# A change to a kernel

A Trainium2 kernel in Tile for eight cores. Each change is traced through the code before it is run; then its result is given, and at the end why.

## The inputs

From the reference program:

~~~python
kernel_name = 'mk_decoder_postln_d1_seqx_r8_6c7853'
~~~

The reference program's inputs, by name, type and shape, before any split over the cores:

~~~text
x: bfloat16 [32, 64, 256]
ctx_512: bfloat16 [32, 64, 64]
L0_attn_Wq: bfloat16 [256, 256]
L0_attn_bq: bfloat16 [256]
L0_attn_Wk: bfloat16 [256, 256]
L0_attn_bk: bfloat16 [256]
L0_attn_Wv: bfloat16 [256, 256]
L0_attn_bv: bfloat16 [256]
L0_attn_Wo: bfloat16 [256, 256]
L0_attn_bo: bfloat16 [256]
L0_attn_alibi_slopes: bfloat16 [16]
L0_ffn_gate_w: bfloat16 [64, 256]
L0_ffn_w_gate_up: bfloat16 [64, 352, 256]
L0_ffn_w_down: bfloat16 [64, 256, 176]
L0_ffn_ws_gate_up: bfloat16 [704, 256]
L0_ffn_ws_down: bfloat16 [256, 352]
~~~

## The kernel

This version passes the check below.

~~~python
import numpy as np
import concourse.bass as bass
from concourse import mybir
from concourse.kernels.custom_comms import mesh
BF = mybir.dt.bfloat16
F16 = mybir.dt.float16
F32 = mybir.dt.float32
ALU = mybir.AluOpType
AF = mybir.ActivationFunctionType
AX = mybir.AxisListType
C = 64
CAP = 64
NEG = -30000.0
def input_shard_spec():
    ax = ("core_a", "core_b", "hbm")
    return {
        "x": (ax, None, None),
        "ctx_512": (ax, None, None),
        "L0_ffn_w_gate_up": (ax, None, None),
        "L0_ffn_w_down": (ax, None, None),
    }
def bc(ap, axis, n):
    u = ap.unsqueeze(axis)
    shape = list(u.shape)
    shape[axis] = n
    return u.broadcast_to(shape)
def np_bf16(a):
    import ml_dtypes
    return np.asarray(a, dtype=np.float32).astype(ml_dtypes.bfloat16)
def kernel(tc, ins, outs):
    nc = tc.nc
    G = [list(range(8))]
    V, S, PL, PE = nc.vector, nc.scalar, nc.gpsimd, nc.tensor
    p = np.arange(128)
    ident_np = np.eye(128)
    tri_np = (p[:, None] < p[None, :]).astype(np.float32)
    causal_np = np.where((p[:, None] % 64) >= np.arange(64)[None, :], 0.0, NEG).astype(np.float16)
    kmask_np = (p[:, None] // 8 % 4 == np.arange(4)[None, :]).astype(np.float32)
    pos = np.tile(np.arange(64), 4)
    posr_np = np.zeros((128, 256))
    posr_np[0], posr_np[1], posr_np[2] = 1.0, pos, -pos
    aug = np.zeros((128, 2, 4, 4, 32), np.float32)
    aug[2, 0, :, :, 17] = 1.0
    aug[1, 1, :, :, 16] = 1.0
    import ml_dtypes
    words = np.concatenate([
        np_bf16(ident_np).view(np.uint16), np_bf16(tri_np).view(np.uint16), causal_np.view(np.uint16),
        np_bf16(posr_np).view(np.uint16), kmask_np.view(np.uint16).reshape(128, 8)], 1)
    ctab = nc.inline_tensor(np.ascontiguousarray(words).view(ml_dtypes.bfloat16), name="ctab")
    rtab = nc.inline_tensor(np_bf16(aug.reshape(128, 1024)), name="rtab")
    sel_np = (np.arange(64)[:, None, None] % 32 == np.arange(8)[None, :, None]) * np.ones((64, 8, 64))
    stab = nc.inline_tensor(np_bf16(sel_np.reshape(64, 512)), name="stab")
    with tc.sbuf_pool(name="sb", bufs=1) as sb, tc.sbuf_pool(name="wk", bufs=2) as wk, \
            tc.psum_pool(name="ps", bufs=6) as ps, tc.psum_pool(name="pa", bufs=1) as pa:
        def T(shape, dt, name, tag=None):
            return sb.tile(shape, dt, name=name, tag=tag or name)
        def PS(shape, dt, name):
            return ps.tile(shape, dt, name=name, tag="ps")
        def zero(eng, ap):
            eng.memset(ap, 0.0)
        xflat = ins["x"][:].rearrange("b s d -> (b s) d")
        dum = T([128, 8], F32, "dum")
        augt = T([128, 2, 4, 128], BF, "augt")
        WqP = T([128, 2, 2, 512], BF, "WqP", tag="QT")
        V.memset(dum[:], 0.0)
        x_tm = T([128, 2, 256], BF, "x_tm")
        nc.scalar.dma_start(out=x_tm[:], in_=xflat.rearrange("(t p) d -> p t d", p=128))
        WT = {n: T([128, 2, 256], BF, n + "T") for n in ("Wq", "Wk", "Wv", "Wo")}
        for n in ("Wq", "Wk", "Wv", "Wo"):
            nc.sync.dma_start_transpose(out=WT[n][:], in_=ins["L0_attn_" + n][:, :])
        ct = T([128, 584], BF, "ct")
        nc.scalar.dma_start(out=ct[:], in_=ctab[:, :])
        ident, tri = ct[:, 0:128], ct[:, 128:256]
        cmt = ct[:, 256:320].bitcast(F16)
        posr = ct[:, 320:576]
        cft = ct[:, 576:584].bitcast(F32)
        nc.scalar.dma_start(out=augt[:].rearrange("p a g c -> p (a g c)"), in_=rtab[:, :])
        S.activation(dum[:, 0:1], dum[:, 1:2], AF.Tanh)
        bia = T([1, 5, 256], BF, "bia")
        for i, n in enumerate(("bq", "bk", "bv", "bo")):
            PL.dma_start(out=bia[:, i, :], in_=ins["L0_attn_" + n][:].rearrange("(o c) -> o c", o=1))
        PL.dma_start(out=bia[:, 4, 0:16], in_=ins["L0_attn_alibi_slopes"][:].rearrange("(o h) -> o h", o=1))
        ctx_dup = T([128, 4, 64], BF, "ctx_dup")
        cb2 = ins["ctx_512"][:].rearrange("b s d -> s b d")
        PL.dma_start(out=ctx_dup[0:64], in_=cb2)
        PL.dma_start(out=ctx_dup[64:128], in_=cb2)
        sel = T([64, 8, 64], BF, "sel")
        PL.dma_start(out=sel[:], in_=stab[:, :].rearrange("p (h k) -> p h k", h=8))
        gT = T([128, 2, 64], BF, "gT")
        nc.sync.dma_start_transpose(out=gT[:], in_=ins["L0_ffn_gate_w"][:, :])
        wsT = T([128, 2, 704], BF, "wsT")
        nc.sync.dma_start_transpose(out=wsT[:], in_=ins["L0_ffn_ws_gate_up"][:, :])
        wgT = T([128, 2, 2816], BF, "wgT")
        nc.sync.dma_start_transpose(out=wgT[:], in_=ins["L0_ffn_w_gate_up"][:].rearrange("e f h -> (e f) h"))
        wd_flat = ins["L0_ffn_w_down"][:].rearrange("e h f -> (e h f)")
        wd_rows = ins["L0_ffn_w_down"][:].rearrange("e h f -> (e h) f")
        wsd = T([128, 3, 256], BF, "wsd")
        for m, c0 in enumerate((0, 128, 224)):
            nc.sync.dma_start_transpose(out=wsd[:, m:m + 1, :], in_=ins["L0_ffn_ws_down"][:, c0:c0 + 128])
        wd1 = T([128, 1, 2048], BF, "wd1")
        nc.sync.dma_start_transpose(out=wd1[:], in_=wd_rows[:, 0:128])
        wd2e = T([128, 1, 1792], BF, "wd2e")
        nc.sync.dma_start_transpose(
            out=wd2e[:], in_=wd_flat[112:112 + 1792 * 176].rearrange("(r f) -> r f", f=176)[:, 0:128])
        wd2o = T([128, 1, 2048], BF, "wd2o")
        nc.sync.dma_start_transpose(out=wd2o[:], in_=wd_rows[:, 48:176])
        engs = mybir.EngineType
        with tc.manual_schedule(engines={engs.PE, engs.Activation, engs.DVE, engs.Pool}):
            zero(V, WqP[:].rearrange("p w k c -> p (w k c)").bitcast(F32))
            V_bd = T([128, 4, 8, 34], BF, "V_bd")
            zero(PL, V_bd[:].rearrange("p b m c -> p (b m c)").bitcast(F32))
            bvt = T([128, 2, 256], BF, "bvt")
            zero(PL, bvt[:].rearrange("p a c -> p (a c)").bitcast(F32))
            ctx_bd = T([128, 4, 8, 18], BF, "ctx_bd")
            zero(PL, ctx_bd[:].rearrange("p b m c -> p (b m c)").bitcast(F32))
            for tl, c in ((V_bd, 32), (ctx_bd, 16)):
                PL.memset(tl[0:64, :, :, c:c + 1], 1.0)
                PL.memset(tl[64:128, :, :, c + 1:c + 2], 1.0)
            mhalf = T([128, 2], F32, "mhalf")
            PL.memset(mhalf[:], -0.5)
            onesm = T([128, 128], BF, "onesm")
            PL.memset(onesm[:], 1.0)
            lg = T([128, 2, 66], F32, "lg")
            SENT = -3.0e38
            PL.memset(lg[:, :, 64:66], SENT)
            a16 = lambda i: augt[0:1, i].rearrange("p g (i c) -> p i g c", i=4)
            qkT = [T([128, 4, 256], BF, f"qkT{w}") for w in range(2)]
            xT = T([128, 2, 256], BF, "xT")
            xTp = PS([128, 2, 256], BF, "xTp")
            for t in range(2):
                for kt in range(2):
                    PE.transpose(xTp[:, kt, t * 128:(t + 1) * 128], x_tm[:, t, kt * 128:(kt + 1) * 128], ident)
            V.tensor_copy(xT[:], xTp[:])
            for w, n in enumerate(("Wq", "Wk")):
                for kt in range(2):
                    V.tensor_copy(
                        WqP[:, w, kt, :].rearrange("p (g i c) -> p g i c", g=4, i=4)[:, :, :, 0:16],
                        WT[n][:, kt, :].rearrange("p (i g c) -> p g i c", i=4, g=4))
                V.tensor_copy(a16(w)[:, :, :, 0:16], bia[:, w, :].rearrange("p (i g c) -> p i g c", i=4, g=4))
                V.tensor_copy(a16(w)[:, :, :, 16 + w], bia[:, 4, 0:16].rearrange("p (i g) -> p i g", i=4))
            V.tensor_copy(bvt[0:1], bia[:, 2:4, :])
            for w, n in enumerate(("Wq", "Wk")):
                for half in range(2):
                    pq = PS([128, 2, 256], F32, "pq")
                    for gg in range(2):
                        g = half * 2 + gg
                        for kt in range(2):
                            PE.matmul(pq[:, gg, :], lhsT=WqP[:, w, kt, g * 128:(g + 1) * 128], rhs=xT[:, kt, :],
                                      start=(kt == 0), stop=False)
                        PE.matmul(pq[:, gg, :], lhsT=augt[:, w, g, :], rhs=posr, start=False, stop=True)
                    if half == 0:
                        V.tensor_copy(qkT[w][:, 0:2, :], pq[:])
                    else:
                        S.copy(qkT[w][:, 2:4, :], pq[:])
            qT, kT = qkT
            Sb = [PS([128, 2, 4, 64], F32, f"S{i}") for i in range(4)]
            th = T([128, 2, 16, 64], F16, "th", tag="A0")
            for t in range(2):
                for g in range(4):
                    for bb in range(2):
                        b = 2 * t + bb
                        for i in range(4):
                            PE.matmul(Sb[i][bb * 64:bb * 64 + 64, t, g, :],
                                      lhsT=qT[32 * i:32 * i + 18, g, b * 64:(b + 1) * 64],
                                      rhs=kT[32 * i:32 * i + 18, g, b * 64:(b + 1) * 64],
                                      start=True, stop=True, skip_group_check=True)
                for i in range(4):
                    S.activation(th[:, t, 4 * i:4 * i + 4, :], Sb[i][:, t], AF.Tanh, scale=1.0 / 120.0)
            ctx_rep = T([128, 2, 8, 4, 8], BF, "ctx_rep")
            for t in range(2):
                for bb in range(2):
                    PL.tensor_copy(ctx_rep[bb * 64:bb * 64 + 64, t],
                                   bc(ctx_dup[bb * 64:bb * 64 + 64, 2 * t + bb, :].rearrange("p (g d) -> p g d", g=8), 2, 4))
            PL.tensor_copy(ctx_bd[0:64, :, :, 0:8], ctx_dup[0:64].rearrange("p b (g d) -> p b g d", g=8))
            PL.tensor_copy(ctx_bd[64:128, :, :, 8:16], ctx_dup[64:128].rearrange("p b (g d) -> p b g d", g=8))
            pv = PS([128, 4, 128], F32, "pv")
            for b in range(4):
                for h2 in range(2):
                    for kt in range(2):
                        PE.matmul(pv[h2 * 64:h2 * 64 + 64, b, :], lhsT=xT[:, kt, b * 64:(b + 1) * 64],
                                  rhs=WT["Wv"][:, kt, :].rearrange("p (m h c) -> p m h c", m=8, h=2)[:, :, h2, :],
                                  start=(kt == 0), stop=False, skip_group_check=True)
                    PE.matmul(pv[h2 * 64:h2 * 64 + 64, b, :], lhsT=posr[:, 0:64],
                              rhs=bvt[:, 0, :].rearrange("p (m h c) -> p m h c", m=8, h=2)[:, :, h2, :],
                              start=False, stop=True, skip_group_check=True)
            pvv = pv[:].rearrange("p b (m c) -> p b m c", m=8)
            S.copy(V_bd[0:64, :, :, 0:16], pvv[0:64])
            S.copy(V_bd[64:128, :, :, 16:32], pvv[64:128])
            pc = PS([128, 2, 2, 128], BF, "pc")
            for t in range(2):
                for hh in range(2):
                    PE.transpose(pc[:, t, hh, :], ctx_rep[:, t].rearrange("p g r d -> p (g r d)")[:, hh * 128:(hh + 1) * 128], ident)
            ctxT = T([128, 2, 2, 128], BF, "ctxT")
            S.copy(ctxT[:], pc[:])
            km = T([128, 2, 2, 4, 128], BF, "km")
            def make_km():
                for h in range(4):
                    V.tensor_scalar(km[:, :, :, h].rearrange("p t h c -> p (t h) c"),
                                    ctxT[:].rearrange("p t h c -> p (t h) c"), cft[:, h:h + 1], None, op0=ALU.mult)
            thm = T([128, 2, 16, 64], F16, "thm", tag="A1")
            mf = T([128, 2, 16, 32], F16, "mf")
            mx = T([128, 2, 16], F32, "mx")
            ths = T([128, 2, 16, 64], F16, "ths", tag="A2")
            Pm = T([128, 2, 16, 64], BF, "Pm", tag="A3")
            oTs = T([128, 2, 256], BF, "oTs")
            x1 = T([128, 2, 256], F32, "x1")
            x1b = T([128, 2, 256], BF, "x1b")
            x1T = T([128, 2, 256], BF, "x1T")
            r2 = T([128, 2, 256], F32, "r2")
            x2 = T([128, 2, 256], F32, "x2")
            x2b = T([128, 2, 256], BF, "x2b")
            x2l = T([128, 2, 256], BF, "x2l")
            x2T = T([128, 2, 256], BF, "x2T")
            t8 = T([128, 2, 8], F32, "t8")
            nm = T([128, 2], F32, "nm")
            ex = T([128, 2, 64], F32, "ex")
            Z = T([128, 2], F32, "Z")
            rep = T([128, 2, 66], F32, "rep")
            mask = T([128, 2, 64], BF, "mask")
            PL.memset(t8[:, :, :], SENT)
            iot = T([128, 2, C, 8], BF, "iot")
            PL.iota(iot[:], pattern=[[0, 2], [1, C], [0, 8]], base=1, channel_multiplier=0, allow_small_or_imprecise_dtypes=True)
            def ln_stats(r, nm_, t):
                st = T([128, 6], F32, f"{nm_}st{t}")
                mv = T([128, 2], F32, f"{nm_}mv{t}")
                ve = T([128, 1], F32, f"{nm_}ve{t}")
                rstd = T([128, 1], F32, f"{nm_}rstd{t}")
                V.bn_stats(st[:], r)
                V.bn_aggr(mv[:], st[:])
                V.tensor_scalar(ve[:], mv[:, 1:2], 1e-5, None, op0=ALU.add)
                PL.tensor_tensor(rstd[:], ve[:], mhalf[:, 0:1], op=ALU.pow)
                return mv, rstd
            def ln_apply(r, st, nm_, t, out_bf, out_f32=None):
                mv, rstd = st
                V.tensor_scalar(out_bf, r, mv[:, 0:1], rstd[:], op0=ALU.subtract, op1=ALU.mult)
                if out_f32 is not None:
                    nb = T([128, 1], F32, f"{nm_}nb{t}")
                    V.scalar_tensor_tensor(nb[:], mv[:, 0:1], -1.0, rstd[:], op0=ALU.mult, op1=ALU.mult)
                    S.activation(out_f32, r, AF.Identity, bias=nb[:], scale=rstd[:])
            nmxs = [T([128, 4, 32], BF, f"nmx{t}") for t in range(2)]
            for t in range(2):
                zero(PL, nmxs[t][:].rearrange("p i c -> p (i c)").bitcast(F32))
            def chain(t):
                V.tensor_tensor(thm[:, t], th[:, t], bc(cmt, 1, 16), op=ALU.add)
                V.tensor_tensor(mf[:, t], thm[:, t, :, 0:32], thm[:, t, :, 32:64], op=ALU.max)
                V.tensor_tensor(mf[:, t, :, 0:16], mf[:, t, :, 0:16], mf[:, t, :, 16:32], op=ALU.max)
                V.tensor_reduce(mx[:, t], mf[:, t, :, 0:16], axis=AX.X, op=ALU.max)
                V.tensor_tensor(ths[:, t], thm[:, t], bc(mx[:, t], 2, 64), op=ALU.subtract)
                S.activation(Pm[:, t], ths[:, t], AF.Exp, scale=30.0)
                yield
                pt = PS([128, 8, 128], BF, "pt")
                for m in range(8):
                    PE.transpose(pt[:, m, :], Pm[:, t, 2 * m:2 * m + 2, :].rearrange("p h k -> p (h k)"), ident)
                PT = wk.tile([128, 8, 128], BF, name="PT", tag="PT")
                V.tensor_copy(PT[:], pt[:])
                yield
                po = PS([128, 8, 34], F32, "po")
                for m in range(8):
                    for bb in range(2):
                        PE.matmul(po[bb * 64:bb * 64 + 64, m, :], lhsT=PT[:, m, bb * 64:bb * 64 + 64],
                                  rhs=V_bd[:, 2 * t + bb, m, :], start=True, stop=True, skip_group_check=True)
                rs = wk.tile([128, 8, 2], F32, name="rs", tag="rs")
                V.reciprocal(rs[:], po[:, :, 32:34])
                ob = wk.tile([128, 256], BF, name="ob", tag="ob")
                V.tensor_tensor(ob[:].rearrange("p (m h d) -> p m h d", m=8, h=2),
                                po[:, :, 0:32].rearrange("p m (h d) -> p m h d", h=2), bc(rs[:], 3, 16), op=ALU.mult)
                yield
                wo = PS([128, 256], F32, "wo")
                PE.matmul(wo[:], lhsT=ident, rhs=x_tm[:, t], start=True, stop=False)
                PE.matmul(wo[:], lhsT=posr[:, 0:128], rhs=bvt[:, 1, :], start=False, stop=False)
                pot = PS([128, 2, 128], BF, "pot")
                for kt in range(2):
                    PE.transpose(pot[:, kt, :], ob[:, kt * 128:(kt + 1) * 128], ident)
                V.tensor_copy(oTs[:, :, t * 128:(t + 1) * 128], pot[:])
                yield
                for kt in range(2):
                    PE.matmul(wo[:], lhsT=oTs[:, kt, t * 128:(t + 1) * 128], rhs=WT["Wo"][:, kt, :],
                              start=False, stop=(kt == 1))
                st = ln_stats(wo[:], "l1", t)
                yield
                ln_apply(wo[:], st, "l1", t, x1b[:, t], x1[:, t])
                x1Tp = PS([128, 2, 128], BF, "x1Tp")
                for hh in range(2):
                    PE.transpose(x1Tp[:, hh, :], x1b[:, t, hh * 128:(hh + 1) * 128], ident)
                V.tensor_copy(x1T[:, :, t * 128:(t + 1) * 128], x1Tp[:])
                yield
                nmx = nmxs[t]
                Px = T([128, 32, 64], BF, f"Px{t}", tag=f"Y{t}")
                pss = []
                for i in range(4):
                    if t == 1 and i >= 2:
                        pp = pa.tile([128, 2, 4, 64], F32, name=f"pss{t}{i}", tag=f"acc{i - 2}")
                    else:
                        pp = PS([128, 2, 4, 64], F32, "pss")
                    pss.append(pp)
                for hh in range(2):
                    for bb in range(2):
                        for i in range(4):
                            PE.matmul(pss[i][bb * 64:bb * 64 + 64, hh],
                                      lhsT=x1T[32 * i:32 * i + 32, hh, t * 128 + bb * 64:t * 128 + bb * 64 + 64],
                                      rhs=km[32 * i:32 * i + 32, t, hh, :, bb * 64:bb * 64 + 64],
                                      start=(hh == 0), stop=False, skip_group_check=True)
                PXT = T([128, 16, 128], BF, f"PXT{t}", tag=f"Y{2 + t}")
                flat = [p_[:].rearrange("p h r k -> p (h r) k") for p_ in pss]
                for hf in range(2):
                    for i in (2 * hf, 2 * hf + 1):
                        V.tensor_reduce(nmx[:, i, 0:8], flat[i], axis=AX.X, op=ALU.max, negate=True)
                    pnm = PS([64, 128], BF, "pnm")
                    PE.transpose(pnm[:], nmx[:, 2 * hf:2 * hf + 2, :].rearrange("p i c -> p (i c)"), ident)
                    yield
                    nmT = T([64, 128], BF, f"nmT{t}{hf}")
                    V.tensor_copy(nmT[:], pnm[:])
                    for i2 in range(2):
                        PE.matmul(flat[2 * hf + i2], lhsT=nmT[32 * i2:32 * i2 + 8, :], rhs=sel[32 * i2:32 * i2 + 8],
                                  start=False, stop=True, skip_group_check=True)
                    for i in (2 * hf, 2 * hf + 1):
                        S.activation(Px[:, i * 8:i * 8 + 8], flat[i], AF.Exp, scale=float(1.0 / np.sqrt(8.0)))
                yield
                for hf in range(2):
                    pt = PS([128, 8, 128], BF, "ptx")
                    for m in range(8):
                        PE.transpose(pt[:, m, :], Px[:, 16 * hf + 2 * m:16 * hf + 2 * m + 2, :].rearrange("p h k -> p (h k)"), ident)
                    if hf == 0:
                        V.tensor_copy(PXT[:, 8 * hf:8 * hf + 8], pt[:])
                    else:
                        S.copy(PXT[:, 8 * hf:8 * hf + 8], pt[:])
                    yield
                pox = PS([128, 16, 18], F32, "pox")
                for m in range(16):
                    i, hh, rp = m // 4, m // 2 % 2, m % 2
                    for bb in range(2):
                        PE.matmul(pox[bb * 64:bb * 64 + 64, hh * 8 + i * 2 + rp, :], lhsT=PXT[:, m, bb * 64:bb * 64 + 64],
                                  rhs=ctx_bd[:, 2 * t + bb, hh * 4 + i, :], start=True, stop=True, skip_group_check=True)
                rx = wk.tile([128, 16, 2], F32, name="rx", tag="rx")
                V.reciprocal(rx[:], pox[:, :, 16:18])
                xo = wk.tile([128, 256], F32, name="xo", tag="xo")
                V.tensor_tensor(xo[:].rearrange("p (m h d) -> p m h d", m=16, h=2),
                                pox[:, :, 0:16].rearrange("p m (h d) -> p m h d", h=2), bc(rx[:], 3, 8), op=ALU.mult)
                V.tensor_tensor(r2[:, t], xo[:], x1[:, t], op=ALU.add)
                st = ln_stats(r2[:, t], "l2", t)
                yield
                ln_apply(r2[:, t], st, "l2", t, x2b[:, t], x2[:, t])
                x2Tp = PS([128, 2, 128], BF, "x2Tp")
                for hh in range(2):
                    PE.transpose(x2Tp[:, hh, :], x2b[:, t, hh * 128:(hh + 1) * 128], ident)
                V.tensor_copy(x2T[:, :, t * 128:(t + 1) * 128], x2Tp[:])
                yield
                plg = PS([128, 64], F32, "plg")
                for hh in range(2):
                    PE.matmul(plg[:], lhsT=x2T[:, hh, t * 128:(t + 1) * 128], rhs=gT[:, hh, :], start=(hh == 0), stop=(hh == 1))
                V.tensor_copy(lg[:, t, 0:64], plg[:])
                t8r = T([128, 8], F32, f"t8r{t}")
                V.max(t8r[:], lg[:, t, 0:64])
                V.tensor_copy(t8[:, t, 0:6], t8r[:, 0:6])
                V.match_replace(rep[:, t, :], in_to_replace=t8[:, t, :], in_values=lg[:, t, :], imm_value=3.0e38)
                V.tensor_scalar(mask[:, t], rep[:, t, 0:64], 3.0e38, None, op0=ALU.is_equal)
                V.tensor_scalar(nm[:, t:t + 1], t8r[:, 0:1], -1.0, None, op0=ALU.mult)
                S.activation(ex[:, t, :], lg[:, t, 0:64], AF.Exp, bias=nm[:, t:t + 1], accum_out=Z[:, t:t + 1])
                yield
            pgs = {}
            def shared_up(t):
                for m, c0 in enumerate((0, 128, 224)):
                    if t == 0:
                        pgs[m] = PS([128, 2, 256], F32, "pgs")
                    for gu in range(2):
                        for hh in range(2):
                            PE.matmul(pgs[m][:, gu, t * 128:(t + 1) * 128], lhsT=wsT[:, hh, gu * 352 + c0:gu * 352 + c0 + 128],
                                      rhs=x2T[:, hh, t * 128:(t + 1) * 128], start=(hh == 0), stop=(hh == 1))
            chains = [chain(0), chain(1)]
            def step(t):
                next(chains[t], None)
            NSTEP = 14
            step(0)
            step(1)
            make_km()
            step(0)
            for k in range(2, NSTEP):
                step(0)
                if k == NSTEP - 1:
                    shared_up(0)
                step(1)
                if k == 7:
                    zero(PL, wsd[0:32, 2, :].bitcast(F32))
                    for ap in (wd2e[0:16, 0, :], wd2e[64:128, 0, :], wd2o[0:64, 0, :], wd2o[64:80, 0, :]):
                        zero(PL, ap.bitcast(F32))
            step(1)
            shared_up(1)
            for t in range(2):
                for _ in chains[t]:
                    raise AssertionError("chain not finished")
            S.activation(dum[:, 2:3], ex[:, 1, 0:1], AF.Silu)
            em = T([128, 2, 64], F32, "em")
            SS = T([128, 2], F32, "SS")
            den = T([128, 2], F32, "den")
            wgt = T([128, 2, 4, 2, 8], BF, "wgt")
            rank = T([128, 2, 4, 2, 8], BF, "rank")
            prk = PS([128, 2, 64], F32, "prk")
            PE.matmul(prk[:, 0, :], lhsT=tri, rhs=mask[:, 0, :], start=True, stop=True)
            PE.matmul(prk[:, 1, :], lhsT=tri, rhs=mask[:, 1, :], start=True, stop=False)
            PE.matmul(prk[:, 1, :], lhsT=onesm[:, :], rhs=mask[:, 0, :], start=False, stop=True)
            jes = lambda ap: ap.rearrange("p (s j e) -> p j e s", s=8, j=4)
            for t in range(2):
                V.scalar_tensor_tensor(rank[:, t], jes(prk[:, t]), 1.0, jes(mask[:, t]), op0=ALU.add, op1=ALU.mult)
            pcn = PS([128, 64], F32, "pcn")
            for t in range(2):
                PE.matmul(pcn[:], lhsT=onesm[:, :], rhs=mask[:, t, :], start=(t == 0), stop=(t == 1))
            cnt = T([1, 64], BF, "cnt")
            S.copy(cnt[:], pcn[0:1, :])
            cnts = T([1, 8, 64], BF, "cnts")
            mxc = T([1, 1], F32, "mxc")
            mxi = T([1, 1], mybir.dt.int32, "mxi")
            P = T([128, 2, 4, 2, C, 8], BF, "P")
            xsend = [T([128, 8, 2, 128], BF, f"xsend{j}", tag=f"XS{j}") for j in range(4)]
            xrecv = [T([128, 8, 2, 128], BF, f"xrecv{j}", tag=f"A{j}") for j in range(4)]
            ysend = [T([128, 8, 256], BF, f"ysend{j}", tag=f"XS{j}") for j in range(4)]
            yrecv = [T([128, 8, 256], BF, f"yrecv{j}", tag=f"Y{j}") for j in range(4)]
            sact = T([128, 3, 256], BF, "sact")
            QT = T([128, 2, 4, 8, 128], BF, "QT")
            acc = {}
            def make_p(j, rk):
                for t in range(2):
                    V.tensor_tensor(P[:, t, j], iot[:], bc(rk[:, t, j], 2, C), op=ALU.is_equal)
            def dispatch(j):
                for hf in range(2):
                    for hh in range(2):
                        pd = PS([128, 4, 2, 64], F32, "pd")
                        for t in range(2):
                            PE.matmul(pd[:], lhsT=x2b[:, t, hh * 128:(hh + 1) * 128],
                                      rhs=P[:, t, j].rearrange("p e c s -> p s e c")[:, hf * 4:hf * 4 + 4],
                                      start=(t == 0), stop=(t == 1))
                        dst = xsend[j][:, hf * 4:hf * 4 + 4, hh, :]
                        src = pd[:].rearrange("p s e c -> p s (e c)")
                        if hh == 0 and hf == 0:
                            V.tensor_copy(dst, src)
                        else:
                            S.copy(dst, src)
                mesh.tile_mesh_alltoall_device(tc, xrecv[j][:].rearrange("p r h c -> p r (h c)"),
                                               xsend[j][:].rearrange("p r h c -> p r (h c)"),
                                               "R p S f -> S p R f", replica_groups=G, stream=f"x{j}")
            def shared_act():
                for m in range(3):
                    ssil = wk.tile([128, 256], BF, name="ssil", tag="ob")
                    S.activation(ssil[:], pgs[m][:, 0, :], AF.Silu)
                    V.tensor_tensor(sact[:, m, :], pgs[m][:, 1, :], ssil[:], op=ALU.mult)
            def shared_down():
                for t in range(2):
                    acc[t] = pa.tile([128, 256], F32, name=f"acc{t}", tag=f"acc{t}")
                    for m in range(3):
                        PE.matmul(acc[t][:], lhsT=sact[:, m, t * 128:(t + 1) * 128], rhs=wsd[:, m, :], start=(m == 0), stop=False,
                                  skip_group_check=True)
                    for r in (x2b, x2l):
                        PE.matmul(acc[t][:], lhsT=ident, rhs=r[:, t], start=False, stop=False, skip_group_check=True)
            Qs = {}
            def make_q(j):
                for t in range(2):
                    Q = wk.tile([128, 128, 8], BF, name="Q", tag="Q")
                    V.tensor_tensor(Q[:].rearrange("p (e c) s -> p e c s", e=2), P[:, t, j], bc(wgt[:, t, j], 2, C), op=ALU.mult)
                    Qs[t] = Q
            def make_qt(j):
                for t in range(2):
                    pq = PS([128, 8, 128], BF, "pqt")
                    for R in range(8):
                        PE.transpose(pq[:, R, :], Qs[t][:, :, R], ident)
                    S.copy(QT[:, t, j], pq[:])
            def combine(t, j, last=False):
                for R in range(8):
                    PE.matmul(acc[t][:], lhsT=QT[:, t, j, R, :], rhs=yrecv[j][:, R, :], start=False,
                              stop=(last and R == 7), skip_group_check=True)
            acts = {j: {} for j in range(4)}
            def glu(gu, tag):
                sg = wk.tile([128, 8, C], BF, name="sg", tag="sg")
                a = wk.tile([128, 8, C], BF, name=tag, tag=tag)
                S.activation(sg[:], gu[0][:], AF.Silu)
                V.tensor_tensor(a[:], gu[1][:], sg[:], op=ALU.mult)
                return a
            def up_rem(j):
                gu = []
                for k in range(2):
                    pg = PS([128, 8, C], F32, f"pr{k}")
                    for hh in range(2):
                        for e2 in range(2):
                            c0 = (2 * j + e2) * 352 + k * 176 + 112
                            PE.matmul(pg[e2 * 64:e2 * 64 + 64], lhsT=wgT[:, hh, c0:c0 + 64],
                                      rhs=xrecv[j][:, :, hh, e2 * 64:(e2 + 1) * 64], start=(hh == 0), stop=(hh == 1))
                    gu.append(pg)
                acts[j]["r"] = glu(gu, "a2")
            def up_main(j):
                for e2 in range(2):
                    e = 2 * j + e2
                    gu = []
                    for k in range(2):
                        pg = PS([128, 8, C], F32, f"pg{k}")
                        for hh in range(2):
                            PE.matmul(pg[:], lhsT=wgT[:, hh, e * 352 + k * 176:e * 352 + k * 176 + 128],
                                      rhs=xrecv[j][:, :, hh, e2 * 64:(e2 + 1) * 64], start=(hh == 0), stop=(hh == 1))
                        gu.append(pg)
                    acts[j][e2] = glu(gu, f"a1{e2}")
            def down(j):
                for rp in range(4):
                    py = PS([128, 2, 256], F32, "py")
                    for r2_ in range(2):
                        r = rp * 2 + r2_
                        for e2 in range(2):
                            e = 2 * j + e2
                            PE.matmul(py[e2 * 64:e2 * 64 + 64, r2_, :], lhsT=acts[j][e2][:, r, :], rhs=wd1[:, 0, e * 256:(e + 1) * 256],
                                      start=True, stop=False, skip_group_check=True)
                        for e2 in range(2):
                            e = 2 * j + e2
                            w2 = wd2e if e2 == 0 else wd2o
                            PE.matmul(py[e2 * 64:e2 * 64 + 64, r2_, :], lhsT=acts[j]["r"][:, r, :], rhs=w2[:, 0, e * 256:(e + 1) * 256],
                                      start=False, stop=True, skip_group_check=True)
                    if rp % 2 == 0:
                        V.tensor_copy(ysend[j][:, rp * 2:rp * 2 + 2, :], py[:])
                    else:
                        S.copy(ysend[j][:, rp * 2:rp * 2 + 2, :], py[:])
                mesh.tile_mesh_alltoall_device(tc, yrecv[j][:], ysend[j][:], "R p S f -> S p R f", replica_groups=G, stream=f"y{j}")
            o = outs[0][:].rearrange("b s d -> (b s) d").rearrange("(r t p) d -> t p r d", p=128, t=2)
            of = T([128, 2, 256], BF, "of")
            every = [T([128, 8, 256], BF, f"every{t}") for t in range(2)]
            def finish(t):
                st = ln_stats(acc[t][:], "l3", t)
                ln_apply(acc[t][:], st, "l3", t, of[:, t])
                for p0, n in (((0, 128),) if t == 0 else ((0, 64), (64, 64))):
                    mesh.tile_mesh_allgather_device(tc, every[t][p0:p0 + n], of[p0:p0 + n, t], "R p f -> S p R f",
                                                    replica_groups=G, stream=f"o{t}{p0}")
                    (nc.sync if p0 == 0 else nc.scalar).dma_start(out=o[t][p0:p0 + n], in_=every[t][p0:p0 + n])
            make_p(0, rank)
            for t in range(2):
                PL.tensor_tensor(x2l[:, t], x2[:, t], x2b[:, t], op=ALU.subtract)
            make_p(1, rank)
            dispatch(0)
            make_p(2, rank)
            dispatch(1)
            make_p(3, rank)
            dispatch(2)
            V.tensor_tensor(em[:], ex[:], mask[:], op=ALU.mult)
            V.tensor_reduce(SS[:], em[:], axis=AX.X, op=ALU.add)
            V.scalar_tensor_tensor(den[:], Z[:], 1e-20, SS[:], op0=ALU.mult, op1=ALU.add)
            V.reciprocal(den[:], den[:])
            for t in range(2):
                V.tensor_scalar(wgt[:, t], jes(em[:, t]), den[:, t:t + 1], None, op0=ALU.mult)
            dispatch(3)
            make_q(0)
            mesh.tile_mesh_allgather_device(tc, cnts[:], cnt[:], "R p f -> S p R f", replica_groups=G, stream="n")
            shared_act()
            up_rem(0)
            up_main(0)
            shared_down()
            up_rem(1)
            up_main(1)
            make_qt(0)
            make_q(1)
            down(0)
            up_rem(2)
            up_main(2)
            make_qt(1)
            make_q(2)
            down(1)
            up_rem(3)
            up_main(3)
            make_qt(2)
            make_q(3)
            V.tensor_reduce(mxc[:], cnts[:].rearrange("p r e -> p (r e)"), axis=AX.X, op=ALU.max)
            V.tensor_copy(mxi[:], mxc[:])
            combine(0, 0)
            down(2)
            make_qt(3)
            down(3)
            for t, j in ((1, 0), (0, 1), (0, 2), (1, 1), (0, 3), (1, 2), (1, 3)):
                combine(t, j, j == 3)
                if j == 3:
                    finish(t)
            load = nc.values_load(mxi[0:1, 0:1], min_val=0, max_val=256)
            rank2 = T([128, 2, 4, 2, 8], BF, "rank2")
            def extra(n):
                V.tensor_scalar(rank2[:].rearrange("p t j e s -> p (t j e s)"), rank[:].rearrange("p t j e s -> p (t j e s)"),
                                -float(CAP * n), None, op0=ALU.add)
                for j in range(4):
                    xsend[j] = T([128, 8, 2, 128], BF, f"xs{n}{j}", tag=f"XS{j}")
                    xrecv[j] = T([128, 8, 2, 128], BF, f"xr{n}{j}", tag=f"A{j}")
                    make_p(j, rank2)
                    dispatch(j)
                    make_q(j)
                    make_qt(j)
                    up_rem(j)
                    up_main(j)
                    ysend[j] = T([128, 8, 256], BF, f"ys{n}{j}", tag=f"XS{j}")
                    yrecv[j] = T([128, 8, 256], BF, f"yr{n}{j}", tag=f"Y{j}")
                    down(j)
                    for t in range(2):
                        combine(t, j, j == 3)
                for t in range(2):
                    finish(t)
                if (n + 1) * CAP < 256:
                    with tc.If(load > (n + 1) * CAP):
                        extra(n + 1)
            with tc.If(load > CAP):
                extra(1)
~~~

## The check

Each version is built for the chip and then run in the instruction-level simulator with its race detector on. The run must end, and the outputs must be finite and agree with the reference within bounds. A version can fail by a data race, a semaphore race, a deadlock, NaN or inf, wrong values, a read of memory that it has not written, or a refusal by the build. The simulator fills memory that was never written with NaN and refuses most reads of bytes that still belong to an earlier tile. Tile gives a tile its slot at its first write; tiles of one tag take their slots in the order in which the code first writes them, while other ready work may be reordered; a deadlock over slots is found when the kernel is built. The race detector takes semaphore waits and drains, with what follows from them, as order. Queue order serves between TensorE's matmuls and transposes, except in the row-tile case below; on another engine it does not order a compute instruction's write after an earlier compute instruction's read, whatever the distance. It also counts as data races, when nothing orders them, two engines on one PSUM bank and 32-partition quadrant, reads included; two matmuls from different row tiles of one tiling mode into one bank and quadrant; and two Pool instructions in which different Q7 cores both read or both write the same 16 partitions, the cores being counted from each operand's start partition. A wait on an engine's compute instruction covers its earlier compute instructions. Most reads of SBUF or PSUM bytes last written under another tensor's name are refused, padding included.

## Change 1, to the kernel above

~~~diff
--- before.py
+++ after.py
@@ -10,6 +10,9 @@
 AX = mybir.AxisListType
 C = 64
 CAP = 64
+ORDER = ("a1 b1 k a2 a3 b2 a4 b3 a5 b4 a6 b5 a7 a8 b6 a9 b7 a10 z a11 b8 a12 b9 a13 b10 b11 a14 b12 a15 b13 a16 "
+         "b14 s a17 b15 a18 t b16 P b17 b18 Q")
+W = dict(x=7, w=2, v=5, k=3)
 NEG = -30000.0
 def input_shard_spec():
     ax = ("core_a", "core_b", "hbm")
@@ -62,7 +65,15 @@
         dum = T([128, 8], F32, "dum")
         augt = T([128, 2, 4, 128], BF, "augt")
         WqP = T([128, 2, 2, 512], BF, "WqP", tag="QT")
+        wsrc = T([128, 512], BF, "wsrc")
+        V.memset(wsrc[:].bitcast(F32), 1.0)
         V.memset(dum[:], 0.0)
+        def warm(n, out=None):
+            if n:
+                if out is None:
+                    out = PS([128, 512], F32, "wt")[:]
+                for _ in range(n):
+                    PE.matmul(out, lhsT=wsrc[:, 0:128], rhs=wsrc[:], start=True, stop=True, skip_group_check=True)
         x_tm = T([128, 2, 256], BF, "x_tm")
         nc.scalar.dma_start(out=x_tm[:], in_=xflat.rearrange("(t p) d -> p t d", p=128))
         WT = {n: T([128, 2, 256], BF, n + "T") for n in ("Wq", "Wk", "Wv", "Wo")}
@@ -126,11 +137,13 @@
             a16 = lambda i: augt[0:1, i].rearrange("p g (i c) -> p i g c", i=4)
             qkT = [T([128, 4, 256], BF, f"qkT{w}") for w in range(2)]
             xT = T([128, 2, 256], BF, "xT")
+            warm(W["x"])
             xTp = PS([128, 2, 256], BF, "xTp")
             for t in range(2):
                 for kt in range(2):
                     PE.transpose(xTp[:, kt, t * 128:(t + 1) * 128], x_tm[:, t, kt * 128:(kt + 1) * 128], ident)
             V.tensor_copy(xT[:], xTp[:])
+            warm(W["w"])
             for w, n in enumerate(("Wq", "Wk")):
                 for kt in range(2):
                     V.tensor_copy(
@@ -184,19 +197,20 @@
                               rhs=bvt[:, 0, :].rearrange("p (m h c) -> p m h c", m=8, h=2)[:, :, h2, :],
                               start=False, stop=True, skip_group_check=True)
             pvv = pv[:].rearrange("p b (m c) -> p b m c", m=8)
-            S.copy(V_bd[0:64, :, :, 0:16], pvv[0:64])
-            S.copy(V_bd[64:128, :, :, 16:32], pvv[64:128])
             pc = PS([128, 2, 2, 128], BF, "pc")
             for t in range(2):
                 for hh in range(2):
                     PE.transpose(pc[:, t, hh, :], ctx_rep[:, t].rearrange("p g r d -> p (g r d)")[:, hh * 128:(hh + 1) * 128], ident)
             ctxT = T([128, 2, 2, 128], BF, "ctxT")
+            S.copy(V_bd[0:64, :, :, 0:16], pvv[0:64])
+            S.copy(V_bd[64:128, :, :, 16:32], pvv[64:128])
             S.copy(ctxT[:], pc[:])
+            warm(W["v"])
             km = T([128, 2, 2, 4, 128], BF, "km")
             def make_km():
                 for h in range(4):
-                    V.tensor_scalar(km[:, :, :, h].rearrange("p t h c -> p (t h) c"),
-                                    ctxT[:].rearrange("p t h c -> p (t h) c"), cft[:, h:h + 1], None, op0=ALU.mult)
+                    S.activation(km[:, :, :, h].rearrange("p t h c -> p (t h) c"),
+                                 ctxT[:].rearrange("p t h c -> p (t h) c"), AF.Identity, scale=cft[:, h:h + 1])
             thm = T([128, 2, 16, 64], F16, "thm", tag="A1")
             mf = T([128, 2, 16, 32], F16, "mf")
             mx = T([128, 2, 16], F32, "mx")
@@ -237,6 +251,8 @@
                     nb = T([128, 1], F32, f"{nm_}nb{t}")
                     V.scalar_tensor_tensor(nb[:], mv[:, 0:1], -1.0, rstd[:], op0=ALU.mult, op1=ALU.mult)
                     S.activation(out_f32, r, AF.Identity, bias=nb[:], scale=rstd[:])
+            jes = lambda ap: ap.rearrange("p (s j e) -> p j e s", s=8, j=4)
+            rank = T([128, 2, 4, 2, 8], BF, "rank")
             nmxs = [T([128, 4, 32], BF, f"nmx{t}") for t in range(2)]
             for t in range(2):
                 zero(PL, nmxs[t][:].rearrange("p i c -> p (i c)").bitcast(F32))
@@ -282,17 +298,19 @@
                 x1Tp = PS([128, 2, 128], BF, "x1Tp")
                 for hh in range(2):
                     PE.transpose(x1Tp[:, hh, :], x1b[:, t, hh * 128:(hh + 1) * 128], ident)
+                yield
                 V.tensor_copy(x1T[:, :, t * 128:(t + 1) * 128], x1Tp[:])
                 yield
                 nmx = nmxs[t]
                 Px = T([128, 32, 64], BF, f"Px{t}", tag=f"Y{t}")
+                PXT = T([128, 16, 128], BF, f"PXT{t}", tag=f"Y{2 + t}")
                 pss = []
                 for i in range(4):
-                    if t == 1 and i >= 2:
-                        pp = pa.tile([128, 2, 4, 64], F32, name=f"pss{t}{i}", tag=f"acc{i - 2}")
+                    if t == 0 and i >= 2:
+                        pss.append(pa.tile([128, 2, 4, 64], F32, name=f"pss{i}", tag=f"acc{i - 2}"))
                     else:
-                        pp = PS([128, 2, 4, 64], F32, "pss")
-                    pss.append(pp)
+                        pss.append(PS([128, 2, 4, 64], F32, "pss"))
+                flat = [p_[:].rearrange("p h r k -> p (h r) k") for p_ in pss]
                 for hh in range(2):
                     for bb in range(2):
                         for i in range(4):
@@ -300,8 +318,6 @@
                                       lhsT=x1T[32 * i:32 * i + 32, hh, t * 128 + bb * 64:t * 128 + bb * 64 + 64],
                                       rhs=km[32 * i:32 * i + 32, t, hh, :, bb * 64:bb * 64 + 64],
                                       start=(hh == 0), stop=False, skip_group_check=True)
-                PXT = T([128, 16, 128], BF, f"PXT{t}", tag=f"Y{2 + t}")
-                flat = [p_[:].rearrange("p h r k -> p (h r) k") for p_ in pss]
                 for hf in range(2):
                     for i in (2 * hf, 2 * hf + 1):
                         V.tensor_reduce(nmx[:, i, 0:8], flat[i], axis=AX.X, op=ALU.max, negate=True)
@@ -311,11 +327,11 @@
                     nmT = T([64, 128], BF, f"nmT{t}{hf}")
                     V.tensor_copy(nmT[:], pnm[:])
                     for i2 in range(2):
-                        PE.matmul(flat[2 * hf + i2], lhsT=nmT[32 * i2:32 * i2 + 8, :], rhs=sel[32 * i2:32 * i2 + 8],
-                                  start=False, stop=True, skip_group_check=True)
+                        PE.matmul(flat[2 * hf + i2], lhsT=nmT[32 * i2:32 * i2 + 8, :],
+                                  rhs=sel[32 * i2:32 * i2 + 8], start=False, stop=True, skip_group_check=True)
                     for i in (2 * hf, 2 * hf + 1):
                         S.activation(Px[:, i * 8:i * 8 + 8], flat[i], AF.Exp, scale=float(1.0 / np.sqrt(8.0)))
-                yield
+                    yield
                 for hf in range(2):
                     pt = PS([128, 8, 128], BF, "ptx")
                     for m in range(8):
@@ -343,20 +359,30 @@
                 x2Tp = PS([128, 2, 128], BF, "x2Tp")
                 for hh in range(2):
                     PE.transpose(x2Tp[:, hh, :], x2b[:, t, hh * 128:(hh + 1) * 128], ident)
+                yield
                 V.tensor_copy(x2T[:, :, t * 128:(t + 1) * 128], x2Tp[:])
-                yield
                 plg = PS([128, 64], F32, "plg")
                 for hh in range(2):
                     PE.matmul(plg[:], lhsT=x2T[:, hh, t * 128:(t + 1) * 128], rhs=gT[:, hh, :], start=(hh == 0), stop=(hh == 1))
-                V.tensor_copy(lg[:, t, 0:64], plg[:])
+                S.copy(lg[:, t, 0:64], plg[:])
+                yield
                 t8r = T([128, 8], F32, f"t8r{t}")
-                V.max(t8r[:], lg[:, t, 0:64])
+                V.max(t8r[:], plg[:])
                 V.tensor_copy(t8[:, t, 0:6], t8r[:, 0:6])
                 V.match_replace(rep[:, t, :], in_to_replace=t8[:, t, :], in_values=lg[:, t, :], imm_value=3.0e38)
                 V.tensor_scalar(mask[:, t], rep[:, t, 0:64], 3.0e38, None, op0=ALU.is_equal)
+                prk = PS([128, 64], F32, "prk")
+                PE.matmul(prk[:], lhsT=tri, rhs=mask[:, t, :], start=True, stop=(t == 0))
+                if t == 1:
+                    PE.matmul(prk[:], lhsT=onesm[:, :], rhs=mask[:, 0, :], start=False, stop=True)
                 V.tensor_scalar(nm[:, t:t + 1], t8r[:, 0:1], -1.0, None, op0=ALU.mult)
                 S.activation(ex[:, t, :], lg[:, t, 0:64], AF.Exp, bias=nm[:, t:t + 1], accum_out=Z[:, t:t + 1])
                 yield
+                V.scalar_tensor_tensor(rank[:, t], jes(prk[:]), 1.0, jes(mask[:, t]), op0=ALU.add, op1=ALU.mult)
+                yield
+            P = T([128, 2, 4, 2, C, 8], BF, "P")
+            def make_p(t, j, rk):
+                V.tensor_tensor(P[:, t, j], iot[:], bc(rk[:, t, j], 2, C), op=ALU.is_equal)
             pgs = {}
             def shared_up(t):
                 for m, c0 in enumerate((0, 128, 224)):
@@ -369,22 +395,18 @@
             chains = [chain(0), chain(1)]
             def step(t):
                 next(chains[t], None)
-            NSTEP = 14
-            step(0)
-            step(1)
-            make_km()
-            step(0)
-            for k in range(2, NSTEP):
-                step(0)
-                if k == NSTEP - 1:
-                    shared_up(0)
-                step(1)
-                if k == 7:
-                    zero(PL, wsd[0:32, 2, :].bitcast(F32))
-                    for ap in (wd2e[0:16, 0, :], wd2e[64:128, 0, :], wd2o[0:64, 0, :], wd2o[64:80, 0, :]):
-                        zero(PL, ap.bitcast(F32))
-            step(1)
-            shared_up(1)
+            def zeros():
+                zero(PL, wsd[0:32, 2, :].bitcast(F32))
+                for ap in (wd2e[0:16, 0, :], wd2e[64:128, 0, :], wd2o[0:64, 0, :], wd2o[64:80, 0, :]):
+                    zero(PL, ap.bitcast(F32))
+            side = {"k": make_km, "z": zeros, "s": lambda: shared_up(0), "t": lambda: shared_up(1),
+                    "P": lambda: make_p(0, 0, rank), "Q": lambda: make_p(0, 1, rank), "w": lambda: warm(1)}
+            for c in ORDER.split():
+                if c[0] in "ab":
+                    step("ab".index(c[0]))
+                else:
+                    side[c]()
+            warm(W["k"])
             for t in range(2):
                 for _ in chains[t]:
                     raise AssertionError("chain not finished")
@@ -393,14 +415,6 @@
             SS = T([128, 2], F32, "SS")
             den = T([128, 2], F32, "den")
             wgt = T([128, 2, 4, 2, 8], BF, "wgt")
-            rank = T([128, 2, 4, 2, 8], BF, "rank")
-            prk = PS([128, 2, 64], F32, "prk")
-            PE.matmul(prk[:, 0, :], lhsT=tri, rhs=mask[:, 0, :], start=True, stop=True)
-            PE.matmul(prk[:, 1, :], lhsT=tri, rhs=mask[:, 1, :], start=True, stop=False)
-            PE.matmul(prk[:, 1, :], lhsT=onesm[:, :], rhs=mask[:, 0, :], start=False, stop=True)
-            jes = lambda ap: ap.rearrange("p (s j e) -> p j e s", s=8, j=4)
-            for t in range(2):
-                V.scalar_tensor_tensor(rank[:, t], jes(prk[:, t]), 1.0, jes(mask[:, t]), op0=ALU.add, op1=ALU.mult)
             pcn = PS([128, 64], F32, "pcn")
             for t in range(2):
                 PE.matmul(pcn[:], lhsT=onesm[:, :], rhs=mask[:, t, :], start=(t == 0), stop=(t == 1))
@@ -409,7 +423,6 @@
             cnts = T([1, 8, 64], BF, "cnts")
             mxc = T([1, 1], F32, "mxc")
             mxi = T([1, 1], mybir.dt.int32, "mxi")
-            P = T([128, 2, 4, 2, C, 8], BF, "P")
             xsend = [T([128, 8, 2, 128], BF, f"xsend{j}", tag=f"XS{j}") for j in range(4)]
             xrecv = [T([128, 8, 2, 128], BF, f"xrecv{j}", tag=f"A{j}") for j in range(4)]
             ysend = [T([128, 8, 256], BF, f"ysend{j}", tag=f"XS{j}") for j in range(4)]
@@ -417,9 +430,6 @@
             sact = T([128, 3, 256], BF, "sact")
             QT = T([128, 2, 4, 8, 128], BF, "QT")
             acc = {}
-            def make_p(j, rk):
-                for t in range(2):
-                    V.tensor_tensor(P[:, t, j], iot[:], bc(rk[:, t, j], 2, C), op=ALU.is_equal)
             def dispatch(j):
                 for hf in range(2):
                     for hh in range(2):
@@ -520,18 +530,20 @@
             def finish(t):
                 st = ln_stats(acc[t][:], "l3", t)
                 ln_apply(acc[t][:], st, "l3", t, of[:, t])
-                for p0, n in (((0, 128),) if t == 0 else ((0, 64), (64, 64))):
+                for p0, n in ((0, 128),):
                     mesh.tile_mesh_allgather_device(tc, every[t][p0:p0 + n], of[p0:p0 + n, t], "R p f -> S p R f",
                                                     replica_groups=G, stream=f"o{t}{p0}")
-                    (nc.sync if p0 == 0 else nc.scalar).dma_start(out=o[t][p0:p0 + n], in_=every[t][p0:p0 + n])
-            make_p(0, rank)
+                    nc.sync.dma_start(out=o[t][p0:p0 + n], in_=every[t][p0:p0 + n])
+            make_p(1, 0, rank)
+            make_p(1, 1, rank)
             for t in range(2):
                 PL.tensor_tensor(x2l[:, t], x2[:, t], x2b[:, t], op=ALU.subtract)
-            make_p(1, rank)
             dispatch(0)
-            make_p(2, rank)
+            make_p(0, 2, rank)
+            make_p(1, 2, rank)
             dispatch(1)
-            make_p(3, rank)
+            make_p(0, 3, rank)
+            make_p(1, 3, rank)
             dispatch(2)
             V.tensor_tensor(em[:], ex[:], mask[:], op=ALU.mult)
             V.tensor_reduce(SS[:], em[:], axis=AX.X, op=ALU.add)
@@ -578,7 +590,8 @@
                 for j in range(4):
                     xsend[j] = T([128, 8, 2, 128], BF, f"xs{n}{j}", tag=f"XS{j}")
                     xrecv[j] = T([128, 8, 2, 128], BF, f"xr{n}{j}", tag=f"A{j}")
-                    make_p(j, rank2)
+                    for t in range(2):
+                        make_p(t, j, rank2)
                     dispatch(j)
                     make_q(j)
                     make_qt(j)
~~~

### Trace

1. Hunks in order.
 - Constants `ORDER` and `W`.
 - New tile `wsrc` [128,512] BF, memset through an F32 view, and `warm`, which takes a tile of tag "ps" (6 banks) or a given output.
 - `warm(7)` before `xTp`, `warm(2)` before the Wq/Wk copies.
 - V_bd copies moved after the `pc` transposes; `warm(5)`; `make_km` moves from VectorE to ScalarE.
 - `jes` and `rank` defined earlier.
 - Chain: an extra yield before the x1T copy; PXT and `flat` moved; tags acc0/acc1 now serve t == 0; the yield after Exp moves into the hf loop.
 - Chain tail: a yield before the x2T copy, plg in that later segment, `S.copy` to lg, `V.max` on plg, prk and rank inside the chain.
 - `make_p` takes t; the schedule comes from `ORDER` and `side`; `warm(3)`; the old rank block is removed.
 - `finish` uses one gather per t; the `make_p` calls are split, also in `extra`.

2. `wsrc`: the F32 view is [128,256], and each 1.0 gives the bf16 pair 0x0000, 0x3F80, that is 0 and 1. Every byte is written before `warm` reads it. The output [128,512] F32 is 2 KiB, one bank, and nothing reads it. K = 128 and 128 weight columns are legal. SBUF grows by 1 KiB per partition, which is small.

3. Could `warm(5)` wait for a bank for ever? Tag "ps" holds Sb (4), pv and pc there, which is 6. The four Sb banks are given up by the Tanh activations, all written earlier in the code than `warm`, and these need only earlier matmuls. The bank comes free.

4. Moved V_bd copies: pv is read by ScalarE after the pc transposes. V_bd is first read by the po matmuls in segment 3, later in the code. `make_km` on ScalarE takes ctxT (SBUF) with a [128,1] F32 scale, a form that ACTIVATE accepts. `k` runs after b1, while km is read in segment 8. Closed by that order.

5. The segments, counted by yields:
 - 1 Pm; 2 PT; 3 ob; 4 oTs; 5 stats l1; 6 x1Tp transposes; 7 x1T copy.
 - 8 pss and first pnm; 9 first Exp pair; 10 second pnm; 11 second Exp pair.
 - 12 and 13 ptx; 14 pox and stats l2; 15 ln_apply and x2Tp transposes.
 - 16 `V.tensor_copy(x2T[...], x2Tp[:])`, plg, lg; 17 mask, prk, ex; 18 rank.
 `ORDER` names a1 to a18 and b1 to b18, so each chain has 18 steps and the later `next` ends it. The AssertionError does not fire.

6. Banks during the chains. At a8, chain 0 takes two "ps" banks for pss, acc0/acc1 for the other two, and pnm; wo of chain 1 is live. That is 4, and x1Tp at b6 makes 5. By a11 chain 0 has issued all its pss and pnm readers. b8 takes four pss and one pnm, 5; a12's ptx makes 6. b9 issues the readers of pnm and pss 0 and 1 before a13's ptx. No cycle appears.
 From `s`, pgs holds three; a17 has plg and prk, 5; b15's x2Tp finds the sixth, plg being read already in a17. a18 reads prk, then b16 needs one for plg. This also fits.

7. x2T, chain 0: `s` stands after `b14`, and `a16` stands before it: "a16 b14 s". `shared_up(0)` reads `x2T[:, hh, 0:128]`, which a16's copy wrote. Closed by a16.

8. x2T, chain 1: the order string reads "b15 a18 t b16". Does `t` read bytes already written? `shared_up(1)` uses `rhs=x2T[:, hh, t * 128:(t + 1) * 128]`, columns 128:256, for hh 0 and 1. Their only writer is the x2T copy of chain(1).
 In the changed chain the lines are the x2Tp transposes, `yield`, then the copy. By step 5 the transposes end segment 15 and the copy opens segment 16, b16. So b15 leaves the result only in PSUM, and `t` traces its matmuls next.

9. Can anything put the copy first? The block is a `manual_schedule` over TensorE, ScalarE, VectorE and Pool, and Tile's dependencies follow the access history in traced order. When the matmul of `t` is traced, no write to columns 128:256 exists, so there is no read-after-write edge. The later copy instead gets a write-after-read edge on those matmuls. The copy is thus held behind the reads, on every schedule.
 x2T has its own tag and bufs=1; chain 0's copy gave it its slot and wrote only columns 0:128. Columns 128:256 are never written at the time of the read.

10. The consequence: twelve matmuls, m in three, gu in two, hh in two, read never-written SBUF bytes. Filled with NaN, they would carry on into pgs[m][:, gu, 128:256], sact, acc[1] and the output. The read comes before any arithmetic result of it.

11. The remaining tail. `V.max(t8r[:], plg[:])` reads one PSUM input while `S.copy` also reads that bank; both are reads of one tile by two engines, and Tile serializes same-bank pairs within a tensor. match_replace reads lg after the copy; columns 64:66 come from the Pool memset. prk for t == 1 reads mask 0, written in a17, before b17. `P` after b16 reads rank of t 0, written in a18; Q likewise. The split `make_p` calls cover each (t, j) before its dispatch(j).

12. `finish(1)`: one gather over 128 partitions on stream "o10", with its output DMA on sync. It writes `every[1]` and then reads it under Tile's edges. The mesh helper's body is not printed, but t == 0 takes this same shape.

13. The certain fault is step 8: `t` precedes b16, so TensorE reads half of x2T before its first write. Bank pressure and warm-up matmuls do not add an earlier failure. Forecast: an uninitialised read; if that were let through, NaN would follow from the same bytes.

Verdict before the run: it reads memory that it has not written, or goes out of bounds (chance of passing: 4 in 100).

### Result

The version read memory that it had not written, or went out of bounds.

~~~text
concourse.bass_interp.WorkerFailure: Worker process crashed during simulation: 1 (exit code 1), 2 (exit code 1), 3 (exit code 1), 4 (exit code 1), 5 (exit code 1), 6 (exit code 1), 7 (exit code 1), 8 (exit code 1)
Worker 1 raised RuntimeError: Attempt to read data for sbuf tensor x2T_371 (id: 52) accessed memory that's uninitialized
(The other workers' errors are in this exception's `raised`, and on stderr.)
~~~

## Trying a fix

Steps 8 and 10 already found this fault. Worker 1 names `x2T_371`, uninitialized: `ORDER` places `t` before `b16`, so `shared_up(1)` reads columns 128:256 ahead of their only writer. A repair must trace that copy first; moving `t` behind `b16` does so and keeps the new yield.

~~~diff
--- before.py
+++ after.py
@@ -12,5 +12,5 @@
 CAP = 64
 ORDER = ("a1 b1 k a2 a3 b2 a4 b3 a5 b4 a6 b5 a7 a8 b6 a9 b7 a10 z a11 b8 a12 b9 a13 b10 b11 a14 b12 a15 b13 a16 "
-         "b14 s a17 b15 a18 t b16 P b17 b18 Q")
+         "b14 s a17 b15 a18 b16 t P b17 b18 Q")
 W = dict(x=7, w=2, v=5, k=3)
 NEG = -30000.0
~~~

With `b16` first, the copy into `x2T` columns 128:256 is traced before the twelve matmuls of `shared_up(1)`, which gain a read-after-write edge. `t` allocates no bank: `pgs` holds three from `s`, and plg and prk of chain 1 fit in the other three. Both chains still take 18 steps. The remaining risk is a second fault hidden by the first, in the ScalarE `make_km`, the warm-up matmuls or the single gather; none was found in the code. Chance of passing: 88 in 100.

The patched version passed the check.

The run confirms that with `b16` before `t` the version passes, so it hid no second fault that the check finds; the patched version was not run on a chip. It cures the fault: the matmuls of `shared_up(1)` now depend on the copy. Given up is issuing `t` on TensorE ahead of chain 1's plg matmuls. The warm-up matmuls, ScalarE `make_km` and the single gather were tested only together.

## Why change 1 failed

The rule that decides the case is that a matmul's read of SBUF never written is refused; it comes from the check. Tile orders a read only behind writes traced before it. Before the change the x2T copy preceded its `yield`, and `shared_up(1)` came after the final `step(1)`. A chip would be harmed by the failing order: the matmuls would multiply whatever bytes lay there, and pgs feeds sact, acc[1] and the output.

The trace in hindsight. Step 8 decided it, on the segment count of step 5; both hold. The message confirms the read of step 8, and the pass after the swap settles, for the simulator, the doubts left in steps 3, 6, 11 and 12: warm-up banks, bank pressure in the chains, the shared reads of plg, and the single gather. Step 12 rested on the mesh helper, whose body is not printed; step 9 rested partly on `manual_schedule`, also not printed. The NaN path of step 10 was not run.

To carry over. When a `yield` is moved across a copy in a generator that a hand-written order string drives, recount the segments and check that every side entry reading bytes that the copy writes stands after the step that now holds it. An entry that reads only other bytes of the tile, as `s` does before `b16`, needs only the steps that write those.
